# A change to a kernel

A Trainium2 kernel in Tile for eight cores. Each change is traced through the code before it is run; then its result is given, and at the end why.

## The inputs

From the reference program:

~~~python
kernel_name = 'mk_seq_preln_d1_jaxref_r8_29f8b2'
~~~

The reference program's inputs, by name, type and shape, before any split over the cores:

~~~text
L0_attn_x: bfloat16 [32, 256, 128]
L0_attn_in_proj_w: bfloat16 [512, 128]
L0_attn_conv_w: bfloat16 [256, 256, 4]
L0_attn_conv_b: bfloat16 [256]
L0_attn_dt_w: bfloat16 [256, 256]
L0_attn_dt_b: bfloat16 [256]
L0_attn_A_log: bfloat16 [256, 16]
L0_attn_D: bfloat16 [256]
L0_attn_B_w: bfloat16 [16, 256]
L0_attn_C_w: bfloat16 [16, 256]
L0_attn_out_w: bfloat16 [128, 256]
L0_ffn_sg_w: bfloat16 [256, 128]
L0_ffn_su_w: bfloat16 [256, 128]
L0_ffn_sd_w: bfloat16 [128, 256]
L0_ffn_router_w: bfloat16 [8, 128]
L0_ffn_routing_bias: bfloat16 [8]
L0_ffn_wg: bfloat16 [8, 256, 128]
L0_ffn_wu: bfloat16 [8, 256, 128]
L0_ffn_wd: bfloat16 [8, 128, 256]
~~~

## The kernel

This version passes the check below.

~~~python
import contextlib
import concourse.bass as bass
from concourse import mybir
from concourse.masks import make_identity
F32 = mybir.dt.float32
FR = mybir.dt.float32r
BF = mybir.dt.bfloat16
F16 = mybir.dt.float16
ALU = mybir.AluOpType
ACT = mybir.ActivationFunctionType
ENG = mybir.EngineType
PSUM = bass.MemoryType.PSUM
DRAM = bass.MemoryType.DRAM
GB = (1, 1, 1, 1)
B0 = (0, 1, 2, 3)
NG = len(GB)
S = 256
NS = 16
LOOK = 14
def input_shard_spec():
    return {"L0_attn_x": (("core_a", "core_b", "hbm"), None, None)}
def kernel(tc, ins, outs):
    nc = tc.nc
    out = outs[0]
    g_ = lambda n: ins["L0_attn_" + n]
    f_ = lambda n: ins["L0_ffn_" + n]
    x = g_("x")
    st = contextlib.ExitStack()
    with st:
        cp = st.enter_context(tc.tile_pool(name="const", bufs=1))
        wp = st.enter_context(tc.tile_pool(name="work", bufs=3))
        dp = st.enter_context(tc.tile_pool(name="dram", bufs=1, space=DRAM))
        psy = st.enter_context(tc.tile_pool(name="psy", bufs=1, space=PSUM))
        psb = st.enter_context(tc.tile_pool(name="psb", bufs=3, space=PSUM))
        psa = st.enter_context(tc.tile_pool(name="psa", bufs=1, space=PSUM))
        psm = st.enter_context(tc.tile_pool(name="psm", bufs=3, space=PSUM))
        def ps(name="pm", dt=F32, n=512):
            return psm.tile([128, n], dt, name=name, tag="pm")
        xs = [cp.tile([128, GB[g], 2, 128], BF, name=f"xs{g}") for g in range(NG)]
        def load_x(g):
            nc.sync.dma_start(out=xs[g][:].rearrange("k b p d -> k b (p d)"),
                              in_=x[B0[g]:B0[g] + GB[g]].rearrange("b (k p) d -> k b (p d)", p=2))
        cwb = wp.tile([128, 2, 2, 1024], BF, name="cwb", tag="wb", bufs=1)
        cw = cwb[:, 0]
        win = cp.tile([128, 4, 128], BF, name="win")
        dtw = cp.tile([128, 2, 256], BF, name="dtw")
        bcw = cp.tile([16, 2, 256], BF, name="bcw")
        alog = cp.tile([128, 2, NS], BF, name="alog")
        vec = cp.tile([128, 3, 2], BF, name="vec")
        outw = cp.tile([128, 256], BF, name="outw")
        rwn = cp.tile([8, 128], BF, name="rwn")
        rb = cp.tile([128, 8], BF, name="rb")
        wgT = cp.tile([128, 9, 256], BF, name="wgT")
        wuT = cp.tile([128, 9, 256], BF, name="wuT")
        wdT = cp.tile([128, 2, 9 * 128], BF, name="wdT")
        cwsrc = g_("conv_w")[:, :, :].rearrange("(o p) i k -> p o (i k)", p=128)
        nc.scalar.dma_start(out=cwb[:, 0, 0], in_=cwsrc[:, 0])
        nc.sync.dma_start(out=cwb[:, 0, 1], in_=cwsrc[:, 1])
        nc.scalar.dma_start(out=win[:], in_=g_("in_proj_w")[:, :].rearrange("(o p) d -> p o d", p=128))
        load_x(0)
        nc.scalar.dma_start(out=dtw[:], in_=g_("dt_w")[:, :].rearrange("(o p) i -> p o i", p=128))
        nc.sync.dma_start(out=bcw[:, 0], in_=g_("B_w")[:, :])
        nc.sync.dma_start(out=bcw[:, 1], in_=g_("C_w")[:, :])
        with nc.allow_non_contiguous_dma(reason="small"):
            for i, n in enumerate(("conv_b", "dt_b", "D")):
                nc.gpsimd.dma_start(out=vec[:, i, :], in_=g_(n)[:].rearrange("(o p) -> p o", p=128))
        nc.sync.dma_start(out=alog[:], in_=g_("A_log")[:, :].rearrange("(o p) n -> p o n", p=128))
        def ffn_loads():
            for g in range(1, NG):
                load_x(g)
            nc.sync.dma_start(out=outw[:], in_=g_("out_w")[:, :])
            nc.sync.dma_start(out=rwn[:], in_=f_("router_w")[:, :])
            nc.sync.dma_start(out=rb[:], in_=f_("routing_bias")[:].unsqueeze(0).to_broadcast([128, 8]))
            nc.sync.dma_start_transpose(out=wgT[:, 8], in_=f_("sg_w")[:, :])
            nc.sync.dma_start_transpose(out=wuT[:, 8], in_=f_("su_w")[:, :])
            nc.sync.dma_start_transpose(out=wdT[:, :, 1024:1152], in_=f_("sd_w")[:, :])
            for w_, dst in (("wg", wgT), ("wu", wuT)):
                nc.sync.dma_start_transpose(out=dst[:, 0:8].rearrange("p e i -> p (e i)"), in_=f_(w_)[:, :, :].flatten_outer_dims())
            nc.sync.dma_start_transpose(out=wdT[:, :, 0:1024], in_=f_("wd")[:, :, :].flatten_outer_dims())
        def late_loads():
            yield
            yield
            yield from clear_scratch(1)
            yield from clear_scratch(0)
        idf = cp.tile([128, 128], F32, name="idf")
        make_identity(nc, idf[:])
        idb = cp.tile([128, 128], BF, name="idb")
        idh = cp.tile([128, 128], F16, name="idh")
        idr = cp.tile([128, 128], FR, name="idr")
        nc.vector.tensor_copy(idb[:], idf[:])
        nc.vector.tensor_copy(idr[:], idf[:])
        nc.vector.tensor_copy(idh[:], idf[:])
        ones1 = cp.tile([128, 512], BF, name="ones1")
        nc.vector.memset(ones1[:], 1.0)
        eps1 = cp.tile([128, 128], BF, name="eps1")
        nc.vector.memset(eps1[:], 1e-6 / 128)
        nhalf = cp.tile([128, 4], F32, name="nhalf")
        nc.gpsimd.memset(nhalf[:], -0.5)
        xT = [cp.tile([128, GB[g], S + 4], FR, name=f"xT{g}") for g in range(NG)]
        for g in range(NG):
            nc.gpsimd.memset(xT[g][:].bitcast(F32), 0.0)
        vecf = cp.tile([128, 3, 2], F32, name="vecf")
        nc.vector.tensor_copy(vecf[:], vec[:])
        dtb2 = cp.tile([128, 2], F32, name="dtb2")
        nc.vector.tensor_scalar(out=dtb2[:], in0=vecf[:, 1], scalar1=0.5, scalar2=None, op0=ALU.mult)
        A = cp.tile([128, 2, NS], F32, name="A")
        nc.scalar.activation(A[:], alog[:], ACT.Exp)
        nc.vector.tensor_scalar(out=A[:], in0=A[:], scalar1=-0.5, scalar2=None, op0=ALU.mult)
        diagD = cp.tile([128, 2, 128], FR, name="diagD")
        cwT = cwb[:, 1].rearrange("p a (k o) -> p a k o", k=4)
        Wc = cp.tile([128, 4, 256], FR, name="Wc")
        dtwT = cp.tile([128, 2, 256], FR, name="dtwT")
        wzT = cp.tile([128, 256], FR, name="wzT")
        bT = cp.tile([128, 2, 16], FR, name="bT")
        cT = cp.tile([128, 2, 128], FR, name="cT")
        nc.gpsimd.memset(cT[:].bitcast(F32), 0.0)
        def prep_mamba():
            cwv = cw.rearrange("p o (i k) -> p o i k", k=4)
            for it in range(2):
                pt = ps("pt", BF, 1024)
                for o in range(2):
                    for k in range(4):
                        c = (k * 2 + o) * 128
                        nc.tensor.transpose(pt[:, c:c + 128], cwv[:, o, it * 128:(it + 1) * 128, k], idb[:])
                d = cwT[:, it].rearrange("p k o -> p (k o)")
                nc.scalar.copy(out=d[:, 0:512], in_=pt[:, 0:512])
                nc.vector.tensor_copy(d[:, 512:1024], pt[:, 512:1024])
            for kk in range(2):
                pc = ps()
                for k2 in range(2):
                    k = kk * 2 + k2
                    for it in range(2):
                        nc.tensor.matmul(pc[:, k2 * 256:(k2 + 1) * 256], lhsT=win[:, it, :], rhs=cwT[:, it, k, :],
                                         start=(it == 0), stop=(it == 1))
                d = Wc[:, kk * 2:kk * 2 + 2].rearrange("p k o -> p (k o)")
                if kk == 0:
                    nc.scalar.copy(out=d, in_=pc[:])
                else:
                    nc.vector.tensor_copy(d, pc[:])
        def prep_mamba2():
            pt = ps("pt", BF, 1024)
            for it in range(2):
                for o in range(2):
                    c = (it * 2 + o) * 128
                    nc.tensor.transpose(pt[:, c:c + 128], dtw[:, o, it * 128:(it + 1) * 128], idb[:])
            for it in range(2):
                for s in range(2):
                    c = 512 + (it * 2 + s) * 16
                    nc.tensor.transpose(pt[:, c:c + 16], bcw[:, s, it * 128:(it + 1) * 128], idb[0:16, 0:16])
            nc.vector.tensor_copy(dtwT[:].rearrange("p a b -> p (a b)"), pt[:, 0:512])
            bcv = pt[:, 512:576].rearrange("p (a s n) -> p a s n", a=2, s=2)
            nc.scalar.copy(out=bT[:], in_=bcv[:, :, 0, :])
            nc.scalar.copy(out=cT[:, :, 0:16], in_=bcv[:, :, 1, :])
        def prep_z():
            pt = ps("pt", BF, 1024)
            for o in range(2):
                nc.tensor.transpose(pt[:, o * 128:128 + o * 128], win[:, 2 + o, :], idb[:])
            nc.scalar.copy(out=wzT[:], in_=pt[:, 0:256])
            for o in range(2):
                nc.vector.tensor_scalar(out=diagD[:, o, :], in0=idf[:], scalar1=vecf[:, 2, o:o + 1], scalar2=None, op0=ALU.mult)
        outwT = cp.tile([128, 2, 128], FR, name="outwT")
        rwT = cp.tile([128, 8], F32, name="rwT")
        def prep_ffn():
            pt = ps("pt", BF, 1024)
            for it in range(2):
                nc.tensor.transpose(pt[:, it * 128:it * 128 + 128], outw[:, it * 128:it * 128 + 128], idb[:])
            nc.tensor.transpose(pt[:, 256:264], rwn[:], idb[0:8, 0:8])
            yield
            nc.scalar.mul(out=outwT[:].rearrange("p a b -> p (a b)"), in_=pt[:, 0:256], mul=0.5)
            nc.scalar.copy(out=rwT[:], in_=pt[:, 256:264])
            yield
        TT = [GB[g] * S for g in range(NG)]
        u = [cp.tile([128, 2, TT[g]], FR, name=f"u{g}") for g in range(NG)]
        dt = [cp.tile([128, 2, TT[g]], F32, name=f"dt{g}") for g in range(NG)]
        sz = [cp.tile([128, 2, TT[g]], F32, name=f"sz{g}") for g in range(NG)]
        dtuT = [cp.tile([128, 2 * GB[g], 256], FR, name=f"dtuT{g}") for g in range(NG)]
        BT = [cp.tile([128, 8, 2, 2], FR, name=f"BT{g}") for g in range(NG)]
        drow = [dp.tile([16, TT[g]], F16, name=f"drow{g}") for g in range(NG)]
        dw = [dp.tile([8, TT[g]], F16, name=f"dw{g}") for g in range(NG)]
        zt = cp.tile([128, 512], F32, name="zt")
        nc.gpsimd.memset(zt[:], 0.0)
        dsc = [dp.tile([128, 32 * 128], F32, name=f"dsc{i}") for i in range(2)]
        def clear_scratch(i):
            for c in range(4):
                nc.sync.dma_start(out=dsc[i][:, 1024 * c:1024 * c + 1024].rearrange("p (c f) -> p c f", c=2),
                                  in_=zt[:].unsqueeze(1).to_broadcast([128, 2, 512]))
                yield
        def scatter_b(g):
            v = dsc[g % 2][:]
            with nc.allow_non_contiguous_dma(reason="diagonal"):
                nc.sync.dma_start(out=bass.AP(v.tensor, v.offset, [[32 * 128 + 1, 128], [128, 32]]),
                                  in_=BT[g][:].rearrange("p q j n -> p (q j n)").bitcast(F32))
        mine = [cp.tile([128, GB[g], 2, 128], BF, name=f"mine{g}") for g in range(NG)]
        Cb = [None] * NG
        ev_all = []
        CQ = 2
        def ln_stats(g, src, name):
            nt = 2 * GB[g]
            stt = wp.tile([128, nt, 6], F32, name=f"st{name}", tag="st")
            mv = wp.tile([128, nt, 2], F32, name=f"mv{name}", tag="mv")
            for i in range(nt):
                nc.vector.bn_stats(out=stt[:, i, :], in_=src(i))
            for i in range(nt):
                nc.vector.bn_aggr(out=mv[:, i, :], in_=stt[:, i, :])
            rs = wp.tile([128, nt], F32, name=f"rs{name}", tag="rs")
            nc.vector.tensor_scalar(out=rs[:], in0=mv[:, :, 1], scalar1=1e-5, scalar2=None, op0=ALU.add)
            nc.gpsimd.tensor_tensor(out=rs[:], in0=rs[:], in1=nhalf[:, 0:nt], op=ALU.pow)
            return mv, rs
        def ln_apply(g, src, dst, st_, eng):
            mv, rs = st_
            for i in range(2 * GB[g]):
                eng.tensor_scalar(out=dst[:, i, :], in0=src(i), scalar1=mv[:, i, 0:1], scalar2=rs[:, i:i + 1],
                                        op0=ALU.subtract, op1=ALU.mult)
        def front_x(g):
            nb, nt = GB[g], 2 * GB[g]
            src = lambda i: xs[g][:, i // 2, i % 2, :]
            st_ = ln_stats(g, src, f"a{g}")
            yield
            xl = wp.tile([128, nt, 128], FR, name=f"xl{g}", tag="xl", bufs=1)
            ln_apply(g, src, xl, st_, nc.gpsimd if g else nc.vector)
            yield
            pt = ps()
            for i in range(nt):
                nc.tensor.matmul(pt[:, i * 128:(i + 1) * 128], lhsT=xl[:, i, :], rhs=idr[:], start=True, stop=True)
            yield
            ptv = pt[:, 0:nt * 128].rearrange("d (b p k) -> d b k p", b=nb, p=2)
            nc.scalar.copy(out=xT[g][:, :, 4:S + 4].rearrange("d b (k p) -> d b k p", p=2), in_=ptv)
        def load_c(g):
            q = len(Cb[g])
            if q < NS // CQ:
                t = wp.tile([128, CQ, TT[g]], F16, name=f"Cb{g}_{q}", tag="Cb", bufs=8)
                nc.sync.dma_start(out=t[:], in_=drow[g][CQ * q:CQ * q + CQ, :].unsqueeze(0).to_broadcast([128, CQ, TT[g]]))
                Cb[g].append(t)
        def front(g):
            nb, nt, T = GB[g], 2 * GB[g], TT[g]
            pus = []
            for o in range(2):
                pu = ps()
                for k in range(4):
                    nc.tensor.matmul(pu[:, 0:T], lhsT=Wc[:, k, o * 128:(o + 1) * 128],
                                     rhs=xT[g][:, :, 1 + k:1 + k + S], start=(k == 0), stop=(k == 3))
                pus.append(pu)
            yield
            for o in range(2):
                nc.scalar.activation(u[g][:, o, :], pus[o][:, 0:T], ACT.Identity, bias=vecf[:, 0, o:o + 1])
            pds = []
            for o in range(2):
                pd = ps()
                for it in range(2):
                    nc.tensor.matmul(pd[:, 0:T], lhsT=dtwT[:, it, o * 128:(o + 1) * 128], rhs=u[g][:, it, :], start=(it == 0), stop=(it == 1))
                pds.append(pd)
            pb = ps()
            for i in range(nt):
                for it in range(2):
                    nc.tensor.matmul(pb[:, i * 16:(i + 1) * 16], lhsT=u[g][:, it, i * 128:(i + 1) * 128], rhs=bT[:, it, :],
                                     start=(it == 0), stop=(it == 1))
            yield
            dth = wp.tile([128, 2, T], F32, name=f"dth{g}", tag="t4", bufs=2)
            for o in range(2):
                nc.scalar.activation(dth[:, o, :], pds[o][:, 0:T], ACT.Tanh, scale=0.5, bias=dtb2[:, o:o + 1])
            nc.scalar.mul(out=BT[g][:].rearrange("p q j n -> p j q n"), in_=pb[:, 0:nt * 16].rearrange("p (j q n) -> p j q n", j=2, n=2), mul=0.5)
            pc = ps()
            for it in range(2):
                nc.tensor.matmul(pc[:, 0:T], lhsT=cT[:, it, :], rhs=u[g][:, it, :], start=(it == 0), stop=(it == 1))
            yield
            nc.vector.tensor_scalar(out=dt[g][:], in0=dth[:], scalar1=1.0, scalar2=2e-4, op0=ALU.add, op1=ALU.max)
            crow = wp.tile([16, T], F16, name=f"crow{g}", tag="th", bufs=3)
            nc.scalar.copy(out=crow[:], in_=pc[0:16, 0:T])
            Cb[g] = []
            if g:
                scatter_b(g)
            else:
                nc.sync.dma_start(out=drow[g][:], in_=crow[:])
                for q in range(8):
                    load_c(g)
            dtu = wp.tile([128, 2, T], FR, name=f"dtu{g}", tag="t4", bufs=2)
            nc.vector.tensor_tensor(out=dtu[:], in0=dt[g][:], in1=u[g][:].bitcast(F32), op=ALU.mult)
            for o in range(2):
                nc.vector.memset(dt[g][:, o].rearrange("p (b t) -> p b t", t=S)[:, :, 0:1], 1e30)
            pts = []
            for h in range(nb):
                pt = ps()
                for i2 in range(2):
                    for o in range(2):
                        c = (i2 * 2 + o) * 128
                        nc.tensor.matmul(pt[:, c:c + 128], lhsT=dtu[:, o, (2 * h + i2) * 128:(2 * h + i2 + 1) * 128], rhs=idr[:],
                                         start=True, stop=True)
                pts.append(pt)
            yield
            for h in range(nb):
                nc.scalar.copy(out=dtuT[g][:, 2 * h:2 * h + 2, :].rearrange("p a d -> p (a d)"), in_=pts[h][:])
            if g:
                nc.sync.dma_start(out=drow[g][:], in_=crow[:])
                yield
        def zpath(g):
            T = TT[g]
            pzs = []
            for o in range(2):
                pz = ps()
                nc.tensor.matmul(pz[:, 0:T], lhsT=wzT[:, o * 128:(o + 1) * 128], rhs=xT[g][:, :, 4:S + 4], start=True, stop=True)
                pzs.append(pz)
            yield
            th = wp.tile([128, 2, T], F32, name="thz", tag="t4", bufs=2)
            for o in range(2):
                nc.scalar.activation(th[:, o], pzs[o][:, 0:T], ACT.Tanh, scale=0.5)
            yield
            for o in range(2):
                nc.vector.scalar_tensor_tensor(out=sz[g][:, o, :], in0=th[:, o], scalar=1.0, in1=pzs[o][:, 0:T], op0=ALU.add, op1=ALU.mult)
            yield
        def units(g):
            return [(g, q, o, b) for q in range(NS // 2) for o in range(2) for b in range(GB[g])]
        allu = [q for g in range(NG) for q in units(g)]
        atile = {}
        def exp_unit(i):
            g, q, o, b = allu[i]
            nb = GB[g]
            if b == 0 and (nb == 2 or o == 0):
                t = wp.tile([128, 2, 2, S], F32, name="a", tag="a", bufs=LOOK // 2 + 1)
                if nb == 2:
                    for j in range(2):
                        nc.scalar.activation(t[:, :, j, :], dt[g][:, o, :].rearrange("p (b t) -> p b t", b=nb), ACT.Exp,
                                             scale=A[:, o, 2 * q + j:2 * q + j + 1])
                    for b2 in range(2):
                        atile[(g, q, o, b2)] = t[:, b2]
                else:
                    for o2 in range(2):
                        for j in range(2):
                            nc.scalar.activation(t[:, o2, j, :], dt[g][:, o2, :], ACT.Exp, scale=A[:, o2, 2 * q + j:2 * q + j + 1])
                        atile[(g, q, o2, 0)] = t[:, o2]
        diag = {}
        Yt = {}
        def diag_unit(g, q):
            t = wp.tile([128, 2, 2, 128], FR, name="diag", tag="diag", bufs=5)
            if g == 0:
                nc.gpsimd.affine_select(out=t[:], in_=BT[g][:, q].bitcast(F32).unsqueeze(3).to_broadcast([128, 2, 2, 128]),
                                        pattern=[[0, 2], [0, 2], [-1, 128]],
                                        compare_op=ALU.is_equal, fill=0.0, base=0, channel_multiplier=1)
            else:
                nc.sync.dma_start(out=t[:].rearrange("p a b t -> p (a b t)").bitcast(F32), in_=dsc[g % 2][:, 512 * q:512 * q + 512])
            diag[(g, q)] = t
        def start_y(g):
            for b in range(GB[g]):
                t = psy.tile([128, 512], F32, name=f"Y{g}_{b}", tag="Y")
                Yt[(g, b)] = t
                for o in range(2):
                    nc.tensor.matmul(t[:, o * S:(o + 1) * S], lhsT=diagD[:, o, :], rhs=u[g][:, o, b * S:(b + 1) * S], start=(o == 0), stop=False,
                                     skip_group_check=True)
        pbt, hct = {}, {}
        DV = lambda i: (i % 3 == 2 if i < 16 else i % 11 == 10) or i >= len(allu) - 2
        def prod_b(i):
            g, q, o, b = allu[i]
            if (g, q) not in diag:
                diag_unit(g, q)
            dg = diag[(g, q)]
            pb = psb.tile([128, 2, 2, 128], F32, name="pb", tag="pb")
            pbt[i] = pb
            nc.tensor.matmul(pb[:], lhsT=eps1[:], rhs=ones1[:], start=True, stop=False, skip_group_check=True)
            for j in range(2):
                nc.tensor.matmul(pb[:, :, j, :], lhsT=dtuT[g][:, 2 * b + j, o * 128:(o + 1) * 128], rhs=dg[:, 2 * b + j, :, :],
                                 start=False, stop=(j == 1), skip_group_check=True)
        def scan_unit(i):
            g, q, o, b = allu[i]
            while len(Cb[g]) < min(NS // CQ, q + 4):
                load_c(g)
            dv = DV(i)
            h = wp.tile([128, 2, S], F16 if dv else F32, name="h", tag="h")
            nc.vector.tensor_tensor_scan(out=h[:].rearrange("p a t -> p (a t)"), data0=atile[(g, q, o, b)].rearrange("p a t -> p (a t)"),
                                         data1=pbt.pop(i)[:].rearrange("p a j t -> p (a j t)"), initial=0.0, op0=ALU.mult, op1=ALU.add)
            hC = wp.tile([128, 2, S], F16 if dv else FR, name="hC", tag="hC", bufs=4)
            eng = nc.vector if dv else nc.gpsimd
            eng.tensor_tensor(out=hC[:], in0=h[:], in1=Cb[g][q][:, :, b * S:(b + 1) * S], op=ALU.mult)
            hct[i] = hC
        def add_y(i):
            g, q, o, b = allu[i]
            hC = hct.pop(i)
            for j in range(2):
                nc.tensor.matmul(Yt[(g, b)][:, o * S:(o + 1) * S], lhsT=idh[:] if DV(i) else idr[:], rhs=hC[:, j, :],
                                 start=False, stop=(q == NS // 2 - 1 and j == 1), skip_group_check=True)
        def top2(g, pp):
            nt = 2 * GB[g]
            nc.vector.tensor_scalar(out=pp[:], in0=pp[:], scalar1=0.5, scalar2=0.5, op0=ALU.mult, op1=ALU.add)
            m8 = wp.tile([128, nt, 8], F32, name=f"m8{g}", tag="m8")
            for i in range(nt):
                nc.vector.max(out=m8[:, i, :], in_=pp[:, i, :])
            ssum = wp.tile([128, nt], F32, name=f"ssum{g}", tag="ssum")
            nc.vector.tensor_tensor(out=ssum[:], in0=m8[:, :, 0], in1=m8[:, :, 1], op=ALU.add)
            nc.vector.memset(m8[:, :, 2:8], -1.0)
            rep = wp.tile([128, nt, 8], F32, name=f"rep{g}", tag="rep")
            for i in range(nt):
                nc.vector.match_replace(out=rep[:, i, :], in_to_replace=m8[:, i, :], in_values=pp[:, i, :], imm_value=0.0)
            rsum = wp.tile([128, nt], F32, name=f"rsum{g}", tag="rsum")
            nc.vector.reciprocal(rsum[:], ssum[:])
            nc.vector.tensor_tensor(out=pp[:], in0=pp[:], in1=rep[:], op=ALU.subtract)
            wv = wp.tile([128, nt, 8], F16, name=f"wv{g}", tag="wv")
            nc.vector.tensor_tensor(out=wv[:], in0=pp[:], in1=rsum[:].unsqueeze(2).to_broadcast([128, nt, 8]), op=ALU.mult)
            return wv
        def finish(g, acc, x1):
            nc.vector.tensor_tensor(out=mine[g][:].rearrange("k b p d -> k (b p) d"), in0=acc[:], in1=x1[:], op=ALU.add)
            nb, tail = GB[g], g == NG - 1
            if not ev_all:
                ev_all.append(cp.tile([128, 8 * 4 * 256], BF, name="every"))
            every = ev_all[0][:, 2048 * B0[g]:2048 * (B0[g] + nb)].rearrange("k (r b f) -> k r b f", r=8, b=nb)
            mv_ = mine[g][:].rearrange("k b p d -> k (b p d)")
            ev = every.rearrange("k r b f -> k r (b f)")
            with tc.collective(replica_groups=[list(range(8))], shared_outs=[ev], sems=1) as cc:
                (recv,) = cc.sems
                inc = cc.remote_dma_broadcast_einops(ev, mv_, remote_sem=recv, repeat="R p f -> S p R f")
                cc.wait_inc(recv, inc, acquire=[ev])
            ov = out[:, :, :].rearrange("(r b) (k p) d -> k r b (p d)", b=4, p=2)
            for b in range(nb):
                if tail:
                    for hf in range(2):
                        (nc.sync if hf else nc.scalar).dma_start(out=ov[:, 4 * hf:4 * hf + 4, B0[g] + b, :], in_=every[:, 4 * hf:4 * hf + 4, b, :])
                else:
                    nc.sync.dma_start(out=ov[:, :, B0[g] + b, :], in_=every[:, :, b, :])
        def post_tail(g):
            T, nt = S, 2
            yz = wp.tile([128, 2, 2, 128], FR, name=f"yz{g}", tag="t4", bufs=2)
            for o in range(2):
                nc.vector.tensor_tensor(out=yz[:, o].rearrange("q p k -> q k p"),
                                        in0=Yt[(g, 0)][:, o * S:(o + 1) * S].rearrange("q (k p) -> q k p", p=2),
                                        in1=sz[g][:, o, :].rearrange("q (k p) -> q k p", p=2), op=ALU.mult)
            px = ps()
            for i in range(nt):
                for o in range(2):
                    nc.tensor.matmul(px[:, i * 128:(i + 1) * 128], lhsT=yz[:, o, i, :], rhs=outwT[:, o, :], start=(o == 0), stop=(o == 1))
            yield
            x1 = wp.tile([128, nt, 128], F32, name=f"x1_{g}", tag="x1", bufs=2)
            nc.vector.tensor_tensor(out=x1[:].rearrange("k i d -> k (i d)"), in0=px[:, 0:nt * 128],
                                    in1=xs[g][:].rearrange("k b p d -> k (b p d)"), op=ALU.add)
            st_ = ln_stats(g, lambda i: x1[:, i, :], f"b{g}")
            yield
            xt = wp.tile([128, nt, 128], F32, name=f"xt{g}", tag="th", bufs=3)
            ln_apply(g, lambda i: x1[:, i, :], xt, st_, nc.vector if g == NG - 1 else nc.gpsimd)
            if g < NG - 1:
                yield
            pt = ps()
            for i in range(nt):
                nc.tensor.transpose(pt[:, i * 128:(i + 1) * 128], xt[:, i, :], idf[:])
            yield
            xtF = wp.tile([128, T], F32, name=f"xtF{g}", tag="th", bufs=3)
            nc.vector.tensor_copy(xtF[:], pt[:, 0:T])
            xtT = wp.tile([128, T], F16, name=f"xtT{g}", tag="xtT", bufs=2)
            nc.scalar.copy(out=xtT[:], in_=pt[:, 0:T])
            pr = ps()
            for i in range(nt):
                nc.tensor.matmul(pr[:, i * 8:(i + 1) * 8], lhsT=xtF[:, i * 128:(i + 1) * 128], rhs=rwT[:], start=True, stop=True)
            lg = wp.tile([128, nt, 8], F32, name=f"lg{g}", tag="lg")
            nc.vector.tensor_tensor(out=lg[:], in0=pr[:, 0:nt * 8].rearrange("p (a b) -> p a b", b=8), in1=rb[:].unsqueeze(1).to_broadcast([128, nt, 8]), op=ALU.add)
            order = [8] + list(range(8))
            sgb = [wp.tile([128, 4, 512], F16, name=f"sgb{c}", tag="a", bufs=LOOK // 2 + 1) for c in range(3)]
            sgt = [sgb[q // 4][:, q % 4] for q in range(9)]
            def gate(q):
                pg = ps()
                for it in range(2):
                    nc.tensor.matmul(pg[:, it * T:(it + 1) * T], lhsT=wgT[:, order[q], it * 128:(it + 1) * 128], rhs=xtT[:], start=True, stop=True)
                nc.scalar.activation(sgt[q], pg[:], ACT.Silu)
            acc = psa.tile([128, nt, 128], F32, name=f"acc{g}", tag="acc")
            hht = {}
            xws = []
            def up(q, rhs, direct):
                pu = psb.tile([128, 512], F32, name="puy", tag="pb")
                for it in range(2):
                    nc.tensor.matmul(pu[:, it * T:(it + 1) * T], lhsT=wuT[:, order[q], it * 128:(it + 1) * 128], rhs=rhs, start=True, stop=True)
                hh = wp.tile([128, 512], F16, name="hh", tag="hh", bufs=3)
                hht[q] = hh
                if direct:
                    nc.vector.tensor_tensor(out=hh[:], in0=sgt[q], in1=pu[:], op=ALU.mult)
                else:
                    us = wp.tile([128, 512], F16, name="us", tag="us")
                    nc.scalar.copy(out=us[:], in_=pu[:])
                    nc.vector.tensor_tensor(out=hh[:], in0=sgt[q], in1=us[:], op=ALU.mult)
            def upx(q):
                up(q, xws[(q - 1) // 2][:, (q - 1) % 2], q % 2 == 1)
            def down(q):
                hh = hht.pop(q)
                for it in range(2):
                    for i in range(nt):
                        nc.tensor.matmul(acc[:, i, :], lhsT=hh[:, it * T + i * 128:it * T + (i + 1) * 128],
                                         rhs=wdT[:, it, order[q] * 128:(order[q] + 1) * 128],
                                         start=(q == 0 and it == 0 and i == 0), stop=(q == 8 and it == 1), skip_group_check=True)
            def scale2(c):
                pw = (psm if c % 2 else psy).tile([128, 2, T], F32, name="pwb", tag="pm" if c % 2 else "Y")
                for j in range(2):
                    for i in range(nt):
                        nc.tensor.matmul(pw[:, j, i * 128:(i + 1) * 128], lhsT=wv[:, i, 2 * c + j:2 * c + j + 1].to_broadcast([128, 128]),
                                         rhs=idh[:], start=True, stop=True)
                xw = wp.tile([128, 2, T], F16, name=f"xw{g}", tag="xwt", bufs=4)
                xb = xtT[:].unsqueeze(1).to_broadcast([128, 2, T])
                if c < 2:
                    nc.vector.tensor_tensor(out=xw[:], in0=xb, in1=pw[:], op=ALU.mult)
                else:
                    pws = wp.tile([128, 2, T], F16, name="pws", tag="us")
                    nc.scalar.copy(out=pws[:], in_=pw[:])
                    nc.vector.tensor_tensor(out=xw[:], in0=xb, in1=pws[:], op=ALU.mult)
                xws.append(xw)
            gate(0)
            gate(1)
            pp = wp.tile([128, nt, 8], F32, name=f"pp{g}", tag="pp")
            nc.scalar.activation(pp[:], lg[:], ACT.Tanh, scale=0.5)
            up(0, xtT[:], True)
            gate(2)
            gate(3)
            wv = top2(g, pp)
            down(0)
            gate(4)
            scale2(0)
            scale2(1)
            gate(5)
            upx(1)
            upx(2)
            gate(6)
            scale2(2)
            upx(3)
            down(1)
            upx(4)
            down(2)
            gate(7)
            scale2(3)
            upx(5)
            down(3)
            gate(8)
            upx(6)
            down(4)
            upx(7)
            down(5)
            upx(8)
            down(6)
            down(7)
            down(8)
            finish(g, acc, x1)
            yield
        def post(g):
            nb, nt, T = GB[g], 2 * GB[g], TT[g]
            tail = g == NG - 1
            yz = wp.tile([128, 2, nb, 2, 128], FR, name=f"yz{g}", tag="t4", bufs=2)
            for b in range(nb):
                for o in range(2):
                    nc.vector.tensor_tensor(out=yz[:, o, b].rearrange("q p k -> q k p"),
                                            in0=Yt[(g, b)][:, o * S:(o + 1) * S].rearrange("q (k p) -> q k p", p=2),
                                            in1=sz[g][:, o, b * S:(b + 1) * S].rearrange("q (k p) -> q k p", p=2), op=ALU.mult)
            px = ps()
            for i in range(nt):
                for o in range(2):
                    nc.tensor.matmul(px[:, i * 128:(i + 1) * 128], lhsT=yz[:, o, i // 2, i % 2, :], rhs=outwT[:, o, :],
                                     start=(o == 0), stop=(o == 1))
            yield
            x1 = wp.tile([128, nt, 128], F32, name=f"x1_{g}", tag="x1", bufs=2)
            nc.vector.tensor_tensor(out=x1[:].rearrange("k i d -> k (i d)"), in0=px[:, 0:nt * 128],
                                    in1=xs[g][:].rearrange("k b p d -> k (b p d)"), op=ALU.add)
            st_ = ln_stats(g, lambda i: x1[:, i, :], f"b{g}")
            yield
            xt = wp.tile([128, nt, 128], F32, name=f"xt{g}", tag="th", bufs=3)
            ln_apply(g, lambda i: x1[:, i, :], xt, st_, nc.vector if g == NG - 1 else nc.gpsimd)
            if g < NG - 1:
                yield
            pt = ps()
            for i in range(nt):
                nc.tensor.transpose(pt[:, i * 128:(i + 1) * 128], xt[:, i, :], idf[:])
            yield
            xtF = wp.tile([128, T], F32, name=f"xtF{g}", tag="th", bufs=3)
            nc.vector.tensor_copy(xtF[:], pt[:, 0:T])
            xtT = wp.tile([128, T], F16, name=f"xtT{g}", tag="xtT", bufs=2)
            nc.scalar.copy(out=xtT[:], in_=pt[:, 0:T])
            pr = ps()
            for i in range(nt):
                nc.tensor.matmul(pr[:, i * 8:(i + 1) * 8], lhsT=xtF[:, i * 128:(i + 1) * 128], rhs=rwT[:], start=True, stop=True)
            yield
            lg = wp.tile([128, nt, 8], F32, name=f"lg{g}", tag="lg")
            nc.vector.tensor_tensor(out=lg[:], in0=pr[:, 0:nt * 8].rearrange("p (a b) -> p a b", b=8), in1=rb[:].unsqueeze(1).to_broadcast([128, nt, 8]), op=ALU.add)
            yield
            pp = wp.tile([128, nt, 8], F32, name=f"pp{g}", tag="pp")
            nc.scalar.activation(pp[:], lg[:], ACT.Tanh, scale=0.5)
            yield
            wv = top2(g, pp)
            if not tail:
                pw = ps("pw", F16, 1024)
                for i in range(nt):
                    nc.tensor.transpose(pw[0:8, i * 128:(i + 1) * 128], wv[:, i, :], idh[:])
                yield
            xw = {}
            if not tail:
                wrow = wp.tile([8, T], F16, name=f"wrow{g}", tag="wrow", bufs=1)
                nc.scalar.copy(out=wrow[:], in_=pw[0:8, 0:T])
                nc.sync.dma_start(out=dw[g][:], in_=wrow[:])
                wb = wp.tile([128, 8, T], F16, name=f"wb{g}", tag="wb", bufs=1)
                for q in range(2):
                    nc.sync.dma_start(out=wb[:, 4 * q:4 * q + 4, :], in_=dw[g][4 * q:4 * q + 4, :].unsqueeze(0).to_broadcast([128, 4, T]))
            def scale(e):
                t = wp.tile([128, T], F16, name=f"xw{g}", tag="xw", bufs=4)
                if tail:
                    pw = psb.tile([128, 512], F32, name="pwb", tag="pb")
                    for i in range(nt):
                        nc.tensor.matmul(pw[:, i * 128:(i + 1) * 128], lhsT=wv[:, i, e:e + 1].to_broadcast([128, 128]), rhs=idh[:], start=True, stop=True)
                    nc.vector.tensor_tensor(out=t[:], in0=xtT[:], in1=pw[:, 0:T], op=ALU.mult)
                else:
                    nc.gpsimd.tensor_tensor(out=t[:], in0=xtT[:], in1=wb[:, e, :], op=ALU.mult)
                xw[e] = t
            if not tail:
                for _ in range(2):
                    yield
            acc = psa.tile([128, nt, 128], F32, name=f"acc{g}", tag="acc")
            order = [8] + list(range(8))
            fu = [(e, (0, 1)) for e in order] if nb == 1 else [(e, (it,)) for e in order for it in range(2)]
            pgu, hht, sgu = {}, {}, {}
            def up(q):
                e, its = fu[q]
                pg = ps()
                pu = psy.tile([128, 512], F32, name="puy", tag="Y") if tail else ps()
                rhs_u = xtT[:] if e == 8 else xw[e][:]
                for c, it in enumerate(its):
                    nc.tensor.matmul(pg[:, c * T:(c + 1) * T], lhsT=wgT[:, e, it * 128:(it + 1) * 128], rhs=xtT[:], start=True, stop=True)
                for c, it in enumerate(its):
                    nc.tensor.matmul(pu[:, c * T:(c + 1) * T], lhsT=wuT[:, e, it * 128:(it + 1) * 128], rhs=rhs_u, start=True, stop=True)
                pgu[q] = (pg, pu)
            def gate(q):
                pg, pu = pgu.pop(q)
                sg = wp.tile([128, 512], F16, name="sg", tag="sg")
                nc.scalar.activation(sg[:], pg[:], ACT.Silu)
                if tail and q % 2 == 0:
                    sgu[q] = (sg, pu)
                else:
                    us = wp.tile([128, 512], F16, name="us", tag="us")
                    nc.scalar.copy(out=us[:], in_=pu[:])
                    sgu[q] = (sg, us)
            def mul(q):
                hh = wp.tile([128, 512], F16, name="hh", tag="hh", bufs=3)
                a_, b_ = sgu.pop(q)
                nc.vector.tensor_tensor(out=hh[:], in0=a_[:], in1=b_[:], op=ALU.mult)
                hht[q] = hh
            def down(q):
                e, its = fu[q]
                hh = hht.pop(q)
                for c, it in enumerate(its):
                    for i in range(nt):
                        nc.tensor.matmul(acc[:, i, :], lhsT=hh[:, c * T + i * 128:c * T + (i + 1) * 128], rhs=wdT[:, it, e * 128:(e + 1) * 128],
                                         start=(q == 0 and c == 0 and i == 0), stop=(q == len(fu) - 1 and it == 1), skip_group_check=True)
            scale(0)
            yield
            scale(1)
            up(0)
            yield "burst"
            for q in range(len(fu) + 2):
                if q < len(fu):
                    gate(q)
                if 1 <= q <= len(fu):
                    mul(q - 1)
                if q + 3 < len(fu) and fu[q + 3][0] not in xw:
                    scale(fu[q + 3][0])
                if q + 1 < len(fu):
                    up(q + 1)
                if q >= 2:
                    down(q - 2)
                yield "end" if q == len(fu) - 1 else None
            finish(g, acc, x1)
            yield
        def drain(gen):
            for _ in gen:
                pass
        st.enter_context(tc.manual_schedule(engines={ENG.Activation, ENG.SP}))
        if True:
            ffn_loads()
            prep_mamba()
            drain(front_x(0))
            prep_mamba2()
            drain(front(0))
            prep_z()
            ll = late_loads()
            next(ll)
        with tc.manual_schedule(engines={ENG.PE, ENG.DVE, ENG.Pool}):
            lim = [len(units(0))]
            nxt = [0]
            bursting = set()
            def fronts():
                yield from zpath(0)
                for g in range(1, NG):
                    yield from front_x(g)
                    yield from front(g)
                    yield ("front", g)
                    yield from zpath(g)
            def prep():
                for _ in range(4):
                    yield
                yield from prep_ffn()
            streams = [[fronts(), None], [prep(), None]]
            def step_streams():
                for s_ in list(streams):
                    try:
                        r = next(s_[0])
                    except StopIteration:
                        streams.remove(s_)
                        continue
                    if isinstance(r, tuple):
                        lim[0] += len(units(r[1]))
                    elif r == "burst":
                        bursting.add(s_[1])
                    elif r == "end":
                        bursting.discard(s_[1])
            def pump(upto):
                while nxt[0] < min(upto, lim[0]):
                    exp_unit(nxt[0])
                    nxt[0] += 1
            def ensure(k):
                while lim[0] <= k:
                    step_streams()
                pump(k + 1)
            NU = len(allu)
            fresh = None
            i = 0
            pump(4)
            for k in range(3):
                prod_b(k)
            start_y(0)
            for g in range(NG):
                for k in range(len(units(g))):
                    ensure(i)
                    scan_unit(i)
                    if i + 3 < NU:
                        ensure(i + 3)
                        prod_b(i + 3)
                    if i + 4 < NU and lim[0] > i + 4:
                        g2, q2 = allu[i + 4][:2]
                        while len(Cb[g2]) < min(NS // CQ, q2 + 2):
                            load_c(g2)
                    if i + 8 < NU and lim[0] > i + 8 and allu[i + 8][:2] not in diag:
                        diag_unit(*allu[i + 8][:2])
                    if g > 0 and k == 0:
                        add_y(i - 1)
                    elif g > 0 and k == 1:
                        p = post(g - 1)
                        next(p)
                        fresh = [p, g - 1]
                    elif g > 0 and k == 2:
                        start_y(g)
                        add_y(i - 2)
                        add_y(i - 1)
                    elif i >= 1:
                        add_y(i - 1)
                    i += 1
                    next(ll, None)
                    step_streams()
                    if g == NG - 1 and bursting:
                        step_streams()
                    if fresh:
                        streams.insert(0, fresh)
                        fresh = None
                    if not bursting:
                        pump(min(i + min(LOOK, 5 + i // 3), nxt[0] + 2))
            add_y(i - 1)
            streams.insert(0, [post_tail(NG - 1), NG - 1])
            while streams:
                step_streams()
~~~

## The check

Each version is built for the chip and then run in the instruction-level simulator with its race detector on. The run must end, and the outputs must be finite and agree with the reference within bounds. A version can fail by a data race, a semaphore race, a deadlock, NaN or inf, wrong values, a read of memory that it has not written, or a refusal by the build. The simulator fills memory that was never written with NaN and refuses most reads of bytes that still belong to an earlier tile. Tile gives a tile its slot at its first write; tiles of one tag take their slots in the order in which the code first writes them, while other ready work may be reordered; a deadlock over slots is found when the kernel is built.

## Change 1, to the kernel above

~~~diff
--- before.py
+++ after.py
@@ -363,7 +363,7 @@
             while len(Cb[g]) < min(NS // CQ, q + 4):
                 load_c(g)
             dv = DV(i)
-            h = wp.tile([128, 2, S], F16 if dv else F32, name="h", tag="h")
+            h = wp.tile([128, 2, S], F16 if dv else F32, name="h", tag="h", bufs=4)
             nc.vector.tensor_tensor_scan(out=h[:].rearrange("p a t -> p (a t)"), data0=atile[(g, q, o, b)].rearrange("p a t -> p (a t)"),
                                          data1=pbt.pop(i)[:].rearrange("p a j t -> p (a j t)"), initial=0.0, op0=ALU.mult, op1=ALU.add)
             hC = wp.tile([128, 2, S], F16 if dv else FR, name="hC", tag="hC", bufs=4)
@@ -597,7 +597,7 @@
                     nc.gpsimd.tensor_tensor(out=t[:], in0=xtT[:], in1=wb[:, e, :], op=ALU.mult)
                 xw[e] = t
             if not tail:
-                for _ in range(2):
+                for _ in range(4):
                     yield
             acc = psa.tile([128, nt, 128], F32, name=f"acc{g}", tag="acc")
             order = [8] + list(range(8))
~~~

### Trace

1. The diff, hunk by hunk.
 - Hunk 1: tag `h` in pool `wp` goes from the default 3 slots to `bufs=4`. One slot is [128, 2, 256] F32, 2048 bytes per partition.
 - Hunk 2: in `post(g)` for non-tail groups, `range(2)` of bare yields becomes `range(4)`. No tile is touched directly. Every later step of `post` moves two stream steps: `scale`, `up`, `gate`, `down` on `acc` (pool `psa`, tag `acc`, bufs=1), and `finish`.

2. Hunk 1: is there space? The `const` tiles sum to about 91 KB, of which `every` is 16384 and `u`, `dt`, `sz`, `dtuT` are 32768. The `work` tags sum to about 102 KB, of which `a` is 8*4096, `diag` 5*2048, `Cb` 8192 and `hC` 8192. With 2048 more the total is near 196 KB. The Trainium skill's SBUF page gives about 208 KiB usable, so it fits. The scan writes `h` and the multiply into `hC` reads it in the same call, and a fourth slot only loosens that reuse. Closed.

3. Hunk 2: numbering the yields of `post`. They are 1 after `px`, 2 after `ln_stats`, 3 from `if g < NG - 1`, 4 after the transposes, 5 `pr`, 6 `lg`, 7 `pp`, 8 `pw`, 9 to 12 the waits (formerly 9 to 10), 13 after `scale(0)`, and 14 "burst". Loop trip q yields at 15+q, with "end" at q=8 (23) and the last trip q=10 at 25. The next resumption runs `finish` and yields 26. Before the change these were 12 for burst, 13+q, 21 for end, and 24 for finish.

4. Does `ensure` add steps? `fronts()` gives ("front", 1) at its 12th step (i=11), then at the 24th (i=23) and 36th (i=35). The limits become 32, 48 and 64 well before i+3 reaches 16, 32 and 48. `while lim[0] <= k` never steps, so there is one step per unit, plus the extra one at `if g == NG - 1 and bursting`.

5. Middle trips. `post(1)` makes yield 1 at k=1 of group 2 and is inserted after that trip's step, so yield n falls at k=n. Burst (14) is at k=14, and k=15 gives 15. Are reused slots safe here? `wb(g+1)` is written when yield 9 is approached, and the last `scale` of `wb(g)` is at q=5 (yield 20, early in the next group). `xtT` and `x1` have two slots for two overlapping posts. `xw` has at most three live tiles in four slots. These close.

6. Group 3, with `post(1)` bursting and hence double steps. `post(1)`: k=0 gives 16, 17; k=1 gives 18, 19; k=2 gives 20, 21; k=3 gives 22 and 23 ("end"). `post(2)`: yield 1 at k=1; k=2 gives 2, 3; k=3 gives 4, 5; then single steps, 6 at k=4 through 13 at k=11. `finish(1)` runs at k=6. At k=12 `post(2)` gives 14 (burst), then 15 (q=0). k=13 gives q=1, 2; k=14 gives q=3, 4; k=15 gives q=5, 6. The unit loop ends with `post(2)` at q=6.

7. After the loop: `streams.insert(0, [post_tail(NG - 1), NG - 1])`. The tail therefore goes first in each step.
 - Step 1: tail to `px`; `post(2)` q=7.
 - Step 2: tail to `ln_stats`; q=8.
 - Step 3: tail through the transposes (its `if g < NG - 1: yield` is skipped); q=9, whose `down(7)` is issued.
 - Step 4: the tail has no further yield until after `finish`, so it issues every `gate`, `up` and `down`. Only afterwards does `post(2)` issue q=10, with `down(8)`.
 - Step 5: `finish(2)`.

8. Does this collide on `acc`? The tail's `acc = psa.tile(... tag="acc")` takes its slot at `down(0)`. Pool `psa` has one slot, still held by `acc2`. Its remaining accesses are `down(8)` of `post(2)` on PE and `in0=acc[:]` in `finish(2)` on DVE. Both are coded after the tail's `down(0)`, and `tc.manual_schedule(engines={ENG.PE, ENG.DVE, ENG.Pool})` fixes those queues in code order. The tail's `down(0)` waits for `acc2` to be released, while that release needs `down(8)` behind it on the same PE queue. That is a cycle.

9. Check against the old count. `post(1)` ended at k=2, `post(2)` burst at k=11, and k=15 reached q=8. Post-loop steps were then q=9, q=10 and `finish(2)` at step 3, just before the tail's step 4. The old code met the order with no step to spare, so the count agrees with a passing kernel; two added yields break it.

10. Weighing. The `h` slot is harmless. The yield shift makes the tail's first write of `acc` precede the end of `acc2` in code on one in-order engine, independent of timing. The forecast is a deadlock over the single `acc` slot, found at build.

Verdict before the run: it deadlocks (chance of passing: 4 in 100).

### Result

The version deadlocked.

~~~text
concourse.bass_interp.DeadlockException: Deadlock detected!
Tile acc3_2229 (needed by I-2268, InstMatmult from kernel.py::479) is waiting for a slot of tag 'acc' of pool 'psa' (bufs=1); all of that tag's slots are held by acc2_2005.
If the tiles on a line above must be live at the same time, raise bufs= for their tag or give some of them another tag.
Core 0, ins I-2269, InstMatmult from kernel.py::479 deadlocked waiting for instruction I-2268, InstMatmult from kernel.py::479 to start in instruction I-2269
Core 0, ins I-2270, InstMatmult from kernel.py::479 deadlocked waiting for instruction I-2269, InstMatmult from kernel.py::479 to start in instruction I-2270
Core 0, ins I-2273, InstMatmult from kernel.py::456 deadlocked waiting for instruction I-2271, InstMatmult from kernel.py::479 to start in instruction I-2273
Core 0, ins I-2274, InstMatmult from kernel.py::456 deadlocked waiting for instruction I-2273, InstMatmult from kernel.py::456 to start in instruction I-2274
Core 0, ins I-2275, InstActivation from kernel.py::457 deadlocked waiting for instruction I-2274, InstMatmult from kernel.py::456 to complete in instruction I-2275
Core 0, ins I-2275, InstActivation from kernel.py::457 deadlocked waiting for instruction I-2273, InstMatmult from kernel.py::456 to complete in instruction I-2275
Core 0, ins I-2277, InstMatmult from kernel.py::486 deadlocked waiting for instruction I-2274, InstMatmult from /opt
~~~

## Trying a fix

Steps 7 to 9 found this fault: `acc3_2229`, first written by I-2268 at line 479, waits for the one `psa` slot held by `acc2_2005`. The message is cut after I-2277. `post(2)` needs two resumptions before the tail enters; `psa` cannot grow, since the PSUM pools already take eight banks.

~~~diff
--- before.py
+++ after.py
@@ -748,4 +748,6 @@
                         pump(min(i + min(LOOK, 5 + i // 3), nxt[0] + 2))
             add_y(i - 1)
+            while bursting:
+                step_streams()
             streams.insert(0, [post_tail(NG - 1), NG - 1])
             while streams:
~~~

The loop issues q=7 and q=8 of `post(2)`, whose "end" empties `bursting`. The tail's first three steps then pair with q=9, q=10 and `finish(2)`, so every use of `acc2` is coded before the tail's `down(0)`. Both hunks stay. The new risk is a hidden fault behind the deadlock: the longer bursts share three `pm` slots, but the failing run had passed them. The tail meets the same order as before the change. Chance of passing: 93 in 100.

The patched version passed the check.

The pass confirms that finishing the burst before the tail enters removes the deadlock. It does not prove the fourth `h` slot or the longer wait alone, and the patched version was not run on a chip. The patch cures the fault: it puts q=7 and q=8 of `post(2)` ahead of the tail's first step in code, and both hunks of the change stay. The forecast's "longer bursts" is false: a burst spans yields 14 to 23, nine steps as before, and only starts later.

## Why change 1 failed

The rule is that of a tag with one slot on an engine whose order is fixed: each use of the old tile on that engine must be coded ahead of the new tile's first write. A use on another engine may be coded later only if neither that use nor anything ahead of it in a fixed queue waits, directly or through other work, for that write. It comes from `bufs=1` and the code order under `tc.manual_schedule`. With two waits, `finish(2)` came in the third step after the loop, just ahead of the tail's body, and that alone protected these lines.

On a chip. The build stops while the instructions are being ordered, so no program exists and nothing reaches a chip.

The trace in hindsight. Step 8 decided it, on the count in steps 3, 6 and 7, and step 9 explains why the two added yields were enough. The recount agrees: burst at yield 14, "end" at 23, `finish` at 26, and q=6 at the last unit. The space total in step 2 recounts to about the stated size. One premise is not printed: that `tc.manual_schedule` keeps PE in code order. Step 8 took that from the call, and the message bears it out. The patched version passes with both hunks kept, which agrees with the count.

To carry over. When yields are added to a generator interleaved with others, recount every later step up to the end of the drive loop. Check that no remaining use of a single-slot tile stands behind the next generator's first write of that tag, in the same fixed queue or through work on another engine that waits for that write.
